# A change to a kernel

A Trainium2 kernel in Tile for eight cores. Each change is traced through the code before it is run; then its result is given, and at the end why.

## The inputs

From the reference program:

~~~python
kernel_name = 'mk_sandwich_d1_jaxref_r4_a4320f'
~~~

The reference program's inputs, by name, type and shape, before any split over the cores:

~~~text
L0_attn_x: bfloat16 [4, 1024, 256]
L0_attn_c_attn_w: bfloat16 [768, 256]
L0_attn_c_attn_b: bfloat16 [768]
L0_attn_q2l_w: bfloat16 [32, 16]
L0_attn_q2l_b: bfloat16 [32]
L0_attn_kv2l_w: bfloat16 [32, 16]
L0_attn_kv2l_b: bfloat16 [32]
L0_attn_l2o_w: bfloat16 [16, 32]
L0_attn_l2o_b: bfloat16 [16]
L0_attn_wqk_w: bfloat16 [32, 32]
L0_attn_wqk_b: bfloat16 [32]
L0_attn_cproj_w: bfloat16 [256, 256]
L0_attn_cproj_b: bfloat16 [256]
L0_ffn_w_qkv: bfloat16 [256, 768]
L0_ffn_w_o: bfloat16 [256, 256]
L0_ffn_g1: bfloat16 [256]
L0_ffn_b1: bfloat16 [256]
L0_ffn_wg: bfloat16 [256, 8]
L0_ffn_w1: bfloat16 [8, 256, 1024]
L0_ffn_bb1: bfloat16 [8, 1024]
L0_ffn_w2: bfloat16 [8, 1024, 256]
L0_ffn_bb2: bfloat16 [8, 256]
L0_ffn_g2: bfloat16 [256]
L0_ffn_b2: bfloat16 [256]
~~~

## The kernel

This version passes the check below.

~~~python
import contextlib
import ml_dtypes
import numpy as np
import concourse.bass as bass
from concourse import mybir
from concourse.kernels.custom_comms.operand import DstId, remote_transfer
from concourse.libnrt import PhysicalAddress, get_dma_mask_from_physical, logical_to_physical_core_id
BF = mybir.dt.bfloat16
F32 = mybir.dt.float32
ACT = mybir.ActivationFunctionType
ALU = mybir.AluOpType
I32 = mybir.dt.int32
AX = mybir.AxisListType
P = 128
NEG = -1.0e30
RC_MIN, RC_MAX = 1.0e-33, 1.0e30
SHIFTS = (-30.0, 0.0)
def input_shard_spec():
    return {"L0_attn_x": (("core_a", "core_b"), None, None)}
def _consts():
    bf = ml_dtypes.bfloat16
    cols, names, off = [], {}, 0
    def add(name, a):
        nonlocal off
        full = np.zeros((P, a.shape[1]), np.float32)
        full[: a.shape[0]] = a
        names[name] = (off, a.shape[0], a.shape[1])
        off += a.shape[1]
        cols.append(full)
    i = np.arange(P)
    add("ident", np.eye(P))
    add("i32rep", np.tile(np.eye(32), (1, 8)))
    isl = np.zeros((32, P))
    isl[:, 0:32] = np.eye(32)
    isl[:, 64:96] = np.eye(32)
    add("islot", isl)
    add("bm32", np.kron(np.eye(8), np.ones((16, 32))))
    for p in range(2):
        wm = np.zeros((P, P))
        ks = np.zeros((P, P))
        for s in range(2):
            h = 2 * p + s
            wm[32 * h : 32 * h + 32, 64 * s : 64 * s + 64] = 1.0
            ks[32 * h : 32 * h + 32, 64 * s : 64 * s + 32] = np.eye(32)
        add(f"wm{p}", wm)
        add(f"ks{p}", ks)
    ncrit = off
    mqk = np.where(i[None, :] <= i[:, None], 0.0, NEG)
    add("mask", mqk)
    add("ones", np.ones((P, P)))
    add("i16rep", np.tile(np.eye(16), (1, 8)))
    add("bm16", np.kron(np.eye(8), np.ones((16, 16))))
    cb = np.concatenate(cols, 1).astype(bf)
    L, T = 32, 1024
    inv = (1.0 / 10000.0 ** (np.arange(0, L, 2, dtype=np.float32) / np.float32(L))).astype(np.float32)
    fr = np.outer(np.arange(T, dtype=np.float32), inv).astype(np.float32)
    cos = np.repeat(np.cos(fr), 2, -1).T
    sin = np.repeat(np.sin(fr), 2, -1).T
    rot = np.zeros((32, 32))
    for a in range(16):
        rot[2 * a, 2 * a + 1] = -1.0
        rot[2 * a + 1, 2 * a] = 1.0
    rotT = np.kron(np.eye(4), rot.T)
    kb = np.zeros((P, 1))
    kb[32] = kb[96] = 1.0
    c4, s4 = np.tile(cos, (4, 1)), np.tile(sin, (4, 1))
    cf = np.concatenate([rotT, kb, c4[:, :512], s4[:, :512], c4[:, 512:], s4[:, 512:]], 1).astype(np.float32)
    return cb, names, ncrit, cf
def _phys(logical, node):
    return logical_to_physical_core_id(logical, node, trn_type="TRN2")
def kernel(tc, ins, outs):
    nc = tc.nc
    out = outs[0]
    cb_np, cnames, ncrit, cf_np = _consts()
    cb_d = nc.inline_tensor(cb_np, name="const_bf")
    cf_d = nc.inline_tensor(cf_np, name="const_f32")
    pid = nc.partition_id()
    hh = pid % 2
    V, S, G, PE = nc.vector, nc.scalar, nc.gpsimd, nc.tensor
    mm = PE.matmul
    with contextlib.ExitStack() as st:
        cp = st.enter_context(tc.tile_pool(name="cp", bufs=1))
        wp = st.enter_context(tc.tile_pool(name="wp", bufs=2))
        ptp = st.enter_context(tc.tile_pool(name="ptp", bufs=2))
        ps_d = st.enter_context(tc.tile_pool(name="ps_d", bufs=2, space=bass.MemoryType.PSUM))
        ps_m = st.enter_context(tc.tile_pool(name="ps_m", bufs=3, space=bass.MemoryType.PSUM))
        ps_o = st.enter_context(tc.tile_pool(name="ps_o", bufs=1, space=bass.MemoryType.PSUM))
        def psm(shape, dt=F32, name="m"):
            return ps_m.tile(shape, dt, tag="m", name=name)
        def psd(shape, dt=F32, name="d"):
            return ps_d.tile(shape, dt, tag="d", name=name)
        pss = psm
        turn = [0]
        def psr(shape, dt=F32, name="s"):
            turn[0] += 1
            return (psd if turn[0] % 5 > 2 else psm)(shape, dt, name)
        def load(shape, src, dt=BF, eng=None, name=None):
            t = cp.tile(shape, dt, name=name)
            (eng or nc.sync).dma_start(out=t[:], in_=src)
            return t
        col = lambda n: ins["L0_attn_" + n].rearrange("(n o) -> n o", o=1)
        xr = ins["L0_attn_x"][0].rearrange("(t p) c -> p t c", p=P)
        cb = cp.tile([P, cb_np.shape[1]], BF, name="cb")
        nc.sync.dma_start(out=cb[:, 0:ncrit], in_=cb_d[:, 0:ncrit])
        q2l = load([32, 16], ins["L0_attn_q2l_w"][:, :], name="q2l", eng=nc.scalar)
        kv2l = load([32, 16], ins["L0_attn_kv2l_w"][:, :], name="kv2l", eng=nc.scalar)
        x_sb = cp.tile([P, 8, 256], BF, name="x_sb")
        nc.sync.dma_start(out=x_sb[:, 0:4, :], in_=xr[:, 0:4, :])
        wqk = load([32, 32], ins["L0_attn_wqk_w"][:, :], name="wqk", eng=nc.scalar)
        C = {k: cb[0:r, o : o + n] for k, (o, r, n) in cnames.items()}
        caw = ins["L0_attn_c_attn_w"].rearrange("(j n) c -> n j c", j=3)
        wn = cp.tile([P, 3, 256], BF, name="wn")
        nc.sync.dma_start(out=wn[:], in_=caw[bass.ds(hh * 128, 128), :, :])
        cf = cp.tile([P, cf_np.shape[1]], F32, tag="late", name="cf")
        bqkv = cp.tile([P, 3], BF, name="bqkv")
        cab = ins["L0_attn_c_attn_b"].rearrange("(j n) -> n j", j=3)
        nc.scalar.dma_start(out=bqkv[:], in_=cab[bass.ds(hh * 128, 128), :])
        lb = cp.tile([32, 4], BF, name="lb")
        for j, n in enumerate(("q2l_b", "kv2l_b", "wqk_b")):
            nc.scalar.dma_start(out=lb[:, j : j + 1], in_=col(n))
        nc.sync.dma_start(out=cf[:, 0:129], in_=cf_d[:, 0:129])
        nc.sync.dma_start(out=cf[:, 129:1153], in_=cf_d[:, 129:1153])
        l2o = load([16, 32], ins["L0_attn_l2o_w"][:, :], name="l2o", eng=nc.scalar)
        nc.scalar.dma_start(out=lb[0:16, 3:4], in_=col("l2o_b"))
        nc.sync.dma_start(out=x_sb[:, 4:8, :], in_=xr[:, 4:8, :])
        nc.sync.dma_start(out=cb[:, ncrit:], in_=cb_d[:, ncrit:])
        nc.sync.dma_start(out=cf[:, 1153:2177], in_=cf_d[:, 1153:2177])
        tabs = [(cf[:, 129:641], cf[:, 641:1153]), (cf[:, 1153:1665], cf[:, 1665:2177])]
        rotT, kb1 = cf[:, 0:128], cf[:, 128:129]
        cpw = cp.tile([P, 2, 2, 128], BF, name="cpw")
        cproj = ins["L0_attn_cproj_w"].rearrange("(o p) c -> p o c", p=P)
        nc.sync.dma_start(out=cpw[:, :, 0, :], in_=cproj[:, :, bass.ds(hh * 128, 128)])
        nc.sync.dma_start(out=cpw[:, :, 1, :], in_=cproj[:, :, bass.ds((1 - hh) * 128, 128)])
        row = lambda n: ins["L0_" + n].rearrange("(o n) -> o n", o=1).to_broadcast([P, 256])
        vecs = cp.tile([P, 4, 256], BF, name="vecs")
        cpb = cp.tile([1, 512], BF, name="cpb")
        for j in range(2):
            nc.sync.dma_start(out=cpb[:, 256 * j : 256 * j + 256], in_=ins["L0_attn_cproj_b"].rearrange("(o n) -> o n", o=1))
        wqkv = ins["L0_ffn_w_qkv"].rearrange("(k p) (j n) -> p k j n", p=P, j=3)
        w2n = cp.tile([P, 2, 3, 128], BF, name="w2n")
        for k in range(2):
            nc.sync.dma_start(out=w2n[:, k], in_=wqkv[:, k, :, bass.ds(hh * 128, 128)])
        wo = cp.tile([P, 2, 256], BF, name="wo")
        nc.sync.dma_start(out=wo[:, 0, :], in_=ins["L0_ffn_w_o"][bass.ds(hh * 128, 128), :])
        nc.sync.dma_start(out=wo[:, 1, :], in_=ins["L0_ffn_w_o"][bass.ds((1 - hh) * 128, 128), :])
        for j, n in enumerate(("g1", "b1", "g2", "b2")):
            nc.sync.dma_start(out=vecs[:, j, :], in_=row("ffn_" + n))
        wg = load([P, 2, 8], ins["L0_ffn_wg"].rearrange("(k p) e -> p k e", p=P), name="wg")
        bb1n = load([64, 128], ins["L0_ffn_bb1"].rearrange("e (f p) -> (e f) p", p=P), name="bb1n")
        bb2 = load([8, 256], ins["L0_ffn_bb2"][:, :], name="bb2")
        w1 = cp.tile([P, 8, 2, 1024], BF, name="w1")
        w2 = cp.tile([P, 8, 8, 256], BF, name="w2")
        for e in range(8):
            nc.sync.dma_start(out=w1[:, e], in_=ins["L0_ffn_w1"][e].rearrange("(k p) f -> p k f", p=P))
            nc.sync.dma_start(out=w2[:, e], in_=ins["L0_ffn_w2"][e].rearrange("(k p) n -> p k n", p=P))
        nhalf = cp.tile([P, 8], F32, name="nhalf")
        G.memset(nhalf[:], -0.5)
        wqkT2 = cp.tile([32, 2, 64], BF, name="wqkT2")
        G.memset(wqkT2[:], 0.0)
        yo1 = [cp.tile([P, 512], BF, name=f"yo1_{c}") for c in range(2)]
        yo2 = [cp.tile([P, 256], BF, name=f"yo2_{c}") for c in range(2)]
        gath = nc.dram_tensor("gath", [2, 4, 512, 256], BF)
        tcc = st.enter_context(
            tc.collective(
                replica_groups=[list(range(8))],
                shared_outs=[t[:] for t in (*yo1, *yo2)] + [gath[:, :, :, :]],
                sems=6,
            )
        )
        sems = tcc.sems
        def arms(fn):
            for arm in tc.SwitchCoreId([mybir.EngineType.Pool], n=256):
                fn(arm, arm.logical % 8)
        def send(arm, rank_to, sem, src, dst):
            tgt = _phys(arm.logical - arm.logical % 8 + rank_to, arm.node_id_4)
            mask = get_dma_mask_from_physical(arm.pa.phys, tgt)
            pa = PhysicalAddress.from_phys(tgt)
            tcc.remote_dma_fused(
                [
                    remote_transfer(
                        dst_ids=[DstId(rid=pa.rid, pnc=pa.pnc)],
                        dma_engine_mask=mask,
                        remote_sem=sem.sem,
                        src=src,
                        dst=dst,
                    )
                ]
            )
            return bin(mask).count("1")
        def ln_stats(src_list, pool=False):
            n = len(src_list)
            mv = wp.tile([P, 4, 2], F32, tag="mv", bufs=4, name="mv")
            rs = wp.tile([P, 4], F32, tag="rs", bufs=4, name="rs")
            for i, s in enumerate(src_list):
                bs = wp.tile([P, 6], F32, tag="bs", bufs=4, name="bs")
                V.bn_stats(out=bs[:], in_=s)
                V.bn_aggr(out=mv[:, i, :], in_=bs[:])
            if pool:
                G.tensor_scalar(out=rs[:, 0:n], in0=mv[:, 0:n, 1], scalar1=1e-5, scalar2=None, op0=ALU.add)
                G.tensor_tensor(out=rs[:, 0:n], in0=rs[:, 0:n], in1=nhalf[:, 0:n], op=ALU.pow)
                return mv, rs
            v = wp.tile([P, 4], F32, tag="nv", name="nv")
            u = wp.tile([P, 4], I32, tag="nu", name="nu")
            w = wp.tile([P, 4], F32, tag="nw", name="nw")
            V.tensor_scalar(out=v[:, 0:n], in0=mv[:, 0:n, 1], scalar1=1e-5, scalar2=None, op0=ALU.add)
            V.tensor_scalar(out=u[:, 0:n], in0=v[:, 0:n].bitcast(I32), scalar1=1, scalar2=None, op0=ALU.logical_shift_right)
            V.tensor_scalar(out=w[:, 0:n], in0=mv[:, 0:n, 1], scalar1=1e-5, scalar2=-0.5, op0=ALU.add, op1=ALU.mult)
            V.tensor_scalar(out=rs[:, 0:n].bitcast(I32), in0=u[:, 0:n], scalar1=-1, scalar2=0x5F3759DF, op0=ALU.mult, op1=ALU.add)
            r, v, w = rs[:, 0:n], v[:, 0:n], w[:, 0:n]
            for _ in range(2):
                V.tensor_tensor(out=v, in0=r, in1=r, op=ALU.mult)
                V.tensor_tensor(out=v, in0=v, in1=w, op=ALU.mult)
                V.scalar_tensor_tensor(out=r, in0=v, scalar=1.5, in1=r, op0=ALU.add, op1=ALU.mult)
            return mv, rs
        def norm(dst, src, mv, rs, i, eng=None):
            (eng or V).tensor_scalar(out=dst, in0=src, scalar1=mv[:, i, 0:1], scalar2=rs[:, i : i + 1], op0=ALU.subtract, op1=ALU.mult)
        def trans4(dst, srcs, ps=None):
            t = (ps or psr)([P, 512], BF)
            for i, s in enumerate(srcs):
                PE.transpose(t[:, i * 128 : i * 128 + 128], s, C["ident"])
            V.tensor_copy(out=dst, in_=t[:, 0 : 128 * len(srcs)])
        xnTs = []
        def norm1_stats(c):
            return ln_stats([x_sb[:, 4 * c + i, :] for i in range(4)], pool=c == 0)
        def norm1(c, stats=None):
            mv, rs = stats or norm1_stats(c)
            xn = wp.tile([P, 4, 256], BF, tag="xn", name="xn")
            for i in range(4):
                norm(xn[:, i, :], x_sb[:, 4 * c + i, :], mv, rs, i)
            xnT = wp.tile([P, 2, 512], BF, tag="xT", name="xnT")
            for k in range(2):
                trans4(xnT[:, k, :], [xn[:, i, k * 128 : k * 128 + 128] for i in range(4)])
            xnTs.append(xnT)
        def transpose_to(dst, src, r, n):
            t = psr([P, P], BF)
            PE.transpose(t[0:n, 0:r], src, C["ident"][0:r, 0:r])
            V.tensor_copy(out=dst, in_=t[0:n, 0:r])
        def rep(src, r, n, k):
            t = cp.tile([r, k, n], BF, name=nc.make_name("rep", add_next_id=True))
            V.tensor_copy(out=t[:], in_=src.unsqueeze(1).to_broadcast([r, k, n]))
            return t
        def blk(lhs, rhs, mask, n, name):
            t = psr([P, 256])
            mm(t[:, 0:n], lhs, rhs, start=True, stop=True)
            o = cp.tile([P, n], BF, name=name)
            V.tensor_tensor(out=o[:], in0=t[:, 0:n], in1=mask, op=ALU.mult)
            return o
        wall = cp.tile([P, 4, 2, 256], BF, tag="wall", name="wall")
        def comb(j, b, n, name):
            o = wall[:, 2 * j] if n == 256 else cp.tile([P, 2, n], BF, name=name)
            r = wall[:, 2 * j + 1] if n == 256 else None
            t = psr([P, 2, 256])
            for k in range(2):
                mm(t[:, k, 0:n], wn[:, j, k * 128 : k * 128 + 128], b[:], start=True, stop=True)
            V.tensor_copy(out=o if n == 256 else o[:], in_=t[:, :, 0:n])
            if r is not None:
                tv = t[:].rearrange("p k (a two) -> p (k a) two", two=2)
                rv = r.rearrange("p k (a two) -> p (k a) two", two=2)
                S.mul(out=rv[:, :, 0], in_=tv[:, :, 1], mul=-1.0)
                S.copy(out=rv[:, :, 1], in_=tv[:, :, 0])
            return o, r
        f2 = lambda t: t[:].rearrange("p a b -> p (a b)")
        q1 = [cp.tile([P, 8, 512], BF, tag=f"q{c}", name=f"q1_{c}") for c in range(2)]
        def clear(c):
            for b in range(2):
                G.memset(q1[c][64 * b : 64 * b + 64, 1 - b : 8 : 2, :], 0.0)
        ka1 = cp.tile([P, 4, 1024], BF, name="ka1")
        va1 = cp.tile([P, 8, 8, 17], BF, name="va1")
        q2 = {}
        k2 = {}
        va2 = cp.tile([P, 8, 8, 17], BF, name="va2")
        def qk1(c, m):
            cs = slice(c * 512, c * 512 + 512)
            xnT = xnTs[c]
            for qk, (wa, wb) in enumerate(((wqT, wqTr), (wkT, wkTr))):
                ts = []
                for w, tab, bias in ((wa, tabs[c][0], ba), (wb, tabs[c][1], bb)):
                    t = psm([P, 512], name="pj")
                    for k in range(2):
                        mm(t[:], w[:, k, m * 128 : m * 128 + 128], xnT[:, k, :], start=(k == 0), stop=(k == 1))
                    tt = wp.tile([P, 512], BF, tag="rt", bufs=3, name="rt")
                    j = 2 * qk + m
                    V.scalar_tensor_tensor(out=tt[:], in0=t[:], scalar=bias[:, j : j + 1], in1=tab, op0=ALU.add, op1=ALU.mult)
                    ts.append(tt)
                if c == 0:
                    t = psd([P, 2, 512], name="pj2")
                for p in range(2):
                    w = wsp[p][:] if qk == 0 else C[f"ks{p}"]
                    o = psm([P, 512], name="pj2") if c else t[:, p, :]
                    mm(o[:] if c else o, w, ts[0][:], start=True, stop=False)
                    mm(o[:] if c else o, w, ts[1][:], start=False, stop=True)
                    if c and qk:
                        V.tensor_scalar(out=ka1[:, 2 * m + p, cs], in0=o[:], scalar1=kb1, scalar2=None, op0=ALU.add)
                    elif c:
                        for e in range(2):
                            r = slice(64 * e, 64 * e + 64)
                            V.tensor_scalar(out=q1[c][r, 4 * m + 2 * p + e, :], in0=o[r, :], scalar1=qb[r, :], scalar2=None, op0=ALU.add)
                if c:
                    continue
                if qk:
                    S.activation(out=ka1[:, 2 * m : 2 * m + 2, cs], in_=t[:], func=ACT.Identity, bias=kb1)
                else:
                    for e in range(2):
                        r = slice(64 * e, 64 * e + 64)
                        S.activation(out=q1[c][r, 4 * m + e : 4 * m + 4 : 2, :], in_=t[r], func=ACT.Identity, bias=qb[r, :])
        def v1(c):
            t = psr([P, 4, 128], name="v1")
            for i in range(4):
                for k in range(2):
                    mm(t[:, i, :], xnTs[c][:, k, i * 128 : i * 128 + 128], wvT[:, k, :], start=(k == 0), stop=(k == 1))
            V.tensor_tensor(
                out=va1[:, 4 * c : 4 * c + 4, :, 0:16],
                in0=t[:].rearrange("p i (h d) -> p i h d", d=16),
                in1=bvb[:].rearrange("p (h d) -> p h d", d=16).unsqueeze(1).to_broadcast([P, 4, 8, 16]),
                op=ALU.add,
            )
        class Attn:
            def __init__(self, q, k, va, scale, bias, shift):
                self.q, self.k, self.va, self.scale = q, k, va, scale
                self.shift = shift
                self.bias = bias
                self.yr = {}
                self.bad = {}
            def maxima(self, c, p0, nh=4):
                ng = c + 1
                for h2 in range(0, nh, 2):
                    mx = wp.tile([P, 4, 2, 2], F32, tag="mx", name="mx")
                    for i in range(4):
                        for g in range(ng):
                            n = min(512, (4 * c + i + 1) * 128 - 512 * g)
                            tl = []
                            for e in range(2):
                                j = h2 + e
                                t = pss([P, 512], name="sr")
                                tl.append(t)
                                mm(t[:, 0:n], self.q(c, p0, j, 0)[:, i * 128 : i * 128 + 128], self.k(p0, j, 0)[:, g * 512 : g * 512 + n], start=True, stop=True, skip_group_check=True)
                            for e, t in enumerate(tl):
                                if g == c:
                                    V.tensor_tensor(out=t[:, n - 128 : n], in0=t[:, n - 128 : n], in1=C["mask"], op=ALU.add)
                                V.tensor_reduce(out=mx[:, i, e, g : g + 1], in_=t[:, 0:n], axis=AX.X, op=ALU.max)
                            yield
                    nm = wp.tile([P, 4, 2], BF, tag="nm", name="nm")
                    V.tensor_reduce(out=nm[:], in_=mx[:, :, :, 0:ng], axis=AX.X, op=ALU.max, negate=True)
                    t = pss([2, 512], BF, name="nmT")
                    for i in range(4):
                        PE.transpose(t[:, i * 128 : i * 128 + 128], nm[:, i, :], C["ident"])
                    mr = wp.tile([2, 512], BF, tag="mr", name="mr")
                    V.tensor_copy(out=mr[:], in_=t[:])
                    for e in range(2):
                        nc.sync.dma_start(out=self.shift(c, p0, h2 + e), in_=mr[e : e + 1, :])
            def probs(self, c, p0, nh=4, check=True):
                va = self.va
                if c not in self.yr:
                    self.yr[c] = wp.tile([P, 4, 128], BF, tag="yr", name="yr")
                yr = self.yr[c]
                nf = 4 * c
                W = nf * 512 + 1280
                doff = [nf * 512 + o for o in (0, 512, 896, 1152)]
                po = ps_o.tile([P, 4, nh, 17], F32, tag="o", name="po")
                for h2 in range(0, nh, 2):
                    pt = ptp.tile([P, 2, 4 * 512 + 1280], BF, tag="pt", name="pt")
                    off = 0
                    groups = [[(kb, 0)] for kb in range(nf)] + [[(nf, 0)], [(nf + 1, 128)], [(nf + 2, 256), (nf + 3, 384)]]
                    for grp in groups:
                        ts = psd([P, 2, 512], name="st")
                        w = 0
                        for kb, q0 in grp:
                            n = 512 - q0
                            for e in range(2):
                                mm(
                                    ts[:, e, w : w + n],
                                    self.k(p0, h2 + e, 1)[:, kb * 128 : kb * 128 + 128],
                                    self.q(c, p0, h2 + e, 1)[:, q0:512],
                                    start=True,
                                    stop=True,
                                    skip_group_check=True,
                                )
                            w += n
                        S.activation(out=pt[:, :, off : off + w], in_=ts[:, :, 0:w], func=ACT.Exp, scale=self.scale, bias=self.bias)
                        off += w
                        yield
                    for j in range(4):
                        d = pt[:, :, doff[j] : doff[j] + 128]
                        G.affine_select(out=d, in_=d, pattern=[[0, 2], [1, 128]], compare_op=ALU.is_ge, fill=0.0, base=0, channel_multiplier=-1)
                    for e in range(2):
                        for i in range(4):
                            for kb in range(nf + i + 1):
                                o = kb * 512 + i * 128 if kb < nf else doff[kb - nf] + (i - (kb - nf)) * 128
                                mm(po[:, i, h2 + e, :], pt[:, e, o : o + 128], at(va[:, kb], 2 * p0 + h2 + e), start=(kb == 0), stop=(kb == nf + i))
                rc = wp.tile([P, 4, nh], F32, tag="rc", name="rc")
                V.reciprocal(out=rc[:], in_=po[:, :, :, 16])
                if check:
                    bad = self.bad[c, p0] = wp.tile([P, 4 * nh], BF, tag="bad", bufs=4, name="bad")
                    b1 = wp.tile([P, 4 * nh], BF, tag="bad1", name="bad1")
                    r = rc[:].rearrange("p i h -> p (i h)")
                    V.tensor_scalar(out=b1[:], in0=r, scalar1=RC_MIN, scalar2=None, op0=ALU.is_lt)
                    V.scalar_tensor_tensor(out=bad[:], in0=r, scalar=RC_MAX, in1=b1[:], op0=ALU.is_gt, op1=ALU.add)
                V.tensor_tensor(
                    out=yr[:, :, bass.ds(p0 * 32, 16 * nh)].rearrange("p i (h d) -> p i h d", d=16),
                    in0=po[:, :, :, 0:16],
                    in1=rc[:].unsqueeze(3).to_broadcast([P, 4, nh, 16]),
                    op=ALU.mult,
                )
        shc = cp.tile([P, 2], F32, name="shc")
        for j in range(2):
            G.memset(shc[:, j : j + 1], SHIFTS[j])
        def at(ap, i):
            return ap[:, i, :] if isinstance(i, int) else ap[:, bass.ds(i, 1), :].rearrange("p o n -> p (o n)")
        def shift1(c, p0, j):
            b = 64 * (j % 2) + 32
            return at(q1[c][b : b + 1], 2 * p0 + j)
        rows2 = lambda j, e: slice(32 * j, 32 * j + 16 + e)
        A1 = Attn(
            lambda c, p0, j, e: at(q1[c], 2 * p0 + j), lambda p0, j, e: at(ka1, p0 + j // 2), va1,
            float(32.0**-0.5), shc[:, 0:1], shift1,
        )
        A2 = Attn(
            lambda c, p0, j, e: q2[c][rows2(j, e), p0 // 2, :], lambda p0, j, e: k2[0][rows2(j, e), p0 // 2, :], va2,
            0.25, shc[:, 1:2], None,
        )
        def staged2(c, p0):
            n = 512 * (c + 1)
            hg = bass.ds(p0 // 2, 1)
            qs = wp.tile([64, 512], BF, tag="qs", bufs=1, name="qs")
            ks = wp.tile([64, 1024], BF, tag="ks", bufs=1, name="ks")
            def copy(rows):
                V.tensor_copy(out=qs[:].unsqueeze(1), in_=q2[c][rows, hg, :])
                V.tensor_copy(out=ks[:, 0:n].unsqueeze(1), in_=k2[0][rows, hg, 0:n])
            with tc.If(p0 % 2 == 0) as low:
                copy(slice(0, 64))
            with low.Else():
                copy(slice(64, 128))
            a = Attn(
                lambda c, p0, j, e: qs[rows2(j, e), :], lambda p0, j, e: ks[rows2(j, e), :], va2,
                0.25, shc[:, 1:2], lambda c, p0, j: qs[32 * j + 16 : 32 * j + 17, :],
            )
            a.yr = A2.yr
            return a
        x1o = cp.tile([P, 2, 2, 256], F32, name="x1o")
        late = {}
        M = {}
        def mid_send(c):
            yr = A1.yr[c]
            yT = wp.tile([P, 512], BF, tag="yT", name="yT")
            trans4(yT[:], [yr[:, i, :] for i in range(4)], psm)
            zs = []
            for i2 in range(2):
                t = (pss if c else psm)([P, 2, 256], name="z")
                mm(t[:].rearrange("p i n -> p (i n)"), C["ones"][0:1, :], cpb[:], start=True, stop=True, skip_group_check=True)
                zs.append(t)
            cnt = []
            arms(lambda arm, r: cnt.append(send(arm, r ^ 1, sems[c], yT[:], yo1[c][:])))
            tcc.wait_inc(sems[c], cnt[0], acquire=[yo1[c][:]])
            M[c] = (zs, yT)
        def norm4(c, dst, src, mv, rs):
            for i in range(4):
                norm(dst[:, i, :], src[i], mv, rs, i)
        def mid_ln(c):
            zt, yT = M[c]
            x1 = wp.tile([P, 4, 256], F32, tag="x1", bufs=1, name="x1")
            xb = wp.tile([P, 4, 256], BF, tag="xn", name="xb")
            zs = []
            for i in range(4):
                z = zt[i // 2][:, i % 2, :]
                j = slice(i * 128, i * 128 + 128)
                mm(z, yT[:, j], cpT[:, 0, :], start=False, stop=True, skip_group_check=True)
                mm(z, yo1[c][:, j], cpT[:, 1, :], start=False, stop=True, skip_group_check=True)
                zs.append(z)
            mv, rs = ln_stats(zs, pool=True)
            for i in (1, 3, 0, 2):
                norm(x1[:, i, :], zs[i], mv, rs, i)
                (G if i % 2 else V).tensor_tensor(out=x1[:, i, :], in0=x1[:, i, :], in1=x_sb[:, 4 * c + i, :], op=ALU.add)
            x1s = [x1[:, i, :] for i in range(4)]
            mv, rs = ln_stats(x1s, pool=True)
            norm4(c, xb, x1s, mv, rs)
            nc.sync.dma_start(out=x1o[:, c], in_=x1[:, bass.ds(hh * 2, 2), :])
            M[c] = xb
        def mid_qk(c):
            cs = slice(c * 512, c * 512 + 512)
            xb = M[c]
            xT = wp.tile([P, 2, 512], BF, tag="xT", name="xT")
            for k in range(2):
                trans4(xT[:, k, :], [xb[:, i, k * 128 : k * 128 + 128] for i in range(4)], psm)
            q2[c] = cp.tile([P, 2, 512], BF, tag=f"q{c}", name=f"q2_{c}")
            if c == 0:
                k2[0] = cp.tile([P, 2, 1024], BF, tag="wall", name="ka2")
            for j, dst in ((0, q2[c][:]), (1, k2[0][:, :, cs])):
                for m in range(2):
                    t = (pss if c else psm)([P, 512], name="q2")
                    for k in range(2):
                        mm(t[:], w2s[:, k, j, 4 * m : 4 * m + 4, :].rearrange("p h d -> p (h d)"), xT[:, k, :], start=(k == 0), stop=(k == 1))
                    if j:
                        V.tensor_scalar(out=dst[:, m, :], in0=t[:], scalar1=kb2[:], scalar2=None, op0=ALU.add)
                    else:
                        S.copy(out=dst[:, m, :], in_=t[:])
            M[c] = xT
        def mid_v(c):
            xT = M[c]
            t = psm([P, 4, 128], name="v2")
            for i in range(4):
                for k in range(2):
                    mm(t[:, i, :], xT[:, k, i * 128 : i * 128 + 128], w2n[:, k, 2, :], start=(k == 0), stop=(k == 1))
            V.tensor_copy(out=va2[:, 4 * c : 4 * c + 4, :, 0:16], in_=t[:].rearrange("p i (h d) -> p i h d", d=16))
        def mid_hs(c):
            if c == 0:
                late["hs"] = cp.tile([P, 2, 2, 256], F32, tag="late", name="hs")
            mv, rs = ln_stats([x1o[:, c, i, :] for i in range(2)])
            for i in range(2):
                norm(late["hs"][:, c, i, :], x1o[:, c, i, :], mv, rs, i)
        flag = cp.tile([1, 4], mybir.dt.int32, name="flag")
        def verify(n, A, c):
            t = psm([1, 32], name="nb")
            o = 0
            for p0 in range(4):
                b = A.bad.get((c, p0))
                if b is not None:
                    n_ = b.shape[1]
                    mm(t[:, o : o + n_], C["ones"][:, 0:1], b[:], start=True, stop=True)
                    o += n_
            V.tensor_reduce(out=flag[:, n : n + 1], in_=t[:], axis=AX.X, op=ALU.max)
        def guard(n, A, c):
            v = nc.values_load(flag[0:1, n : n + 1], min_val=0, max_val=256)
            with tc.If(v > 0):
                with tc.For_i(0, 4) as p0:
                    a = A if A is A1 else staged2(c, p0)
                    run(a.maxima(c, p0, 2), a.probs(c, p0, 2, check=False))
        hT = cp.tile([P, 2, 512], BF, name="hT")
        wt = cp.tile([P, 4, 8], F32, name="wt")
        gates = {}
        def post(c):
            yr = A2.yr[c]
            hs = late["hs"]
            yT = wp.tile([P, 512], BF, tag="yT", name="yT")
            trans4(yT[:], [yr[:, i, :] for i in range(4)], psm)
            cnt = []
            def fn(arm, r):
                o = 256 * (1 - r % 2)
                cnt.append(send(arm, r ^ 1, sems[2 + c], yT[:, o : o + 256], yo2[c][:]))
            arms(fn)
            own = wp.tile([P, 256], BF, tag="own", name="own")
            nc.sync.dma_start(out=own[:], in_=yT[:, bass.ds(hh * 256, 256)])
            tcc.wait_inc(sems[2 + c], cnt[0], acquire=[yo2[c][:]])
            for i in range(2):
                t = psm([P, 512], name="o")
                mm(t[:, 0:256], own[:, i * 128 : i * 128 + 128], wo[:, 0, :], start=True, stop=False)
                mm(t[:, 0:256], yo2[c][:, i * 128 : i * 128 + 128], wo[:, 1, :], start=False, stop=True)
                V.tensor_tensor(out=hs[:, c, i, :], in0=t[:, 0:256], in1=hs[:, c, i, :], op=ALU.add)
            mv, rs = ln_stats([hs[:, c, i, :] for i in range(2)], pool=(c == 1))
            lg = wp.tile([P, 2, 8], F32, tag="lg", name="lg")
            em = wp.tile([P, 2, 8], F32, tag="em", name="em")
            gates[c] = (lg, em)
            for i in range(2):
                h = hs[:, c, i, :]
                V.scalar_tensor_tensor(out=h, in0=h, scalar=mv[:, i, 0:1], in1=vecs[:, 0, :], op0=ALU.subtract, op1=ALU.mult)
                V.scalar_tensor_tensor(out=h, in0=h, scalar=rs[:, i : i + 1], in1=vecs[:, 1, :], op0=ALU.mult, op1=ALU.add)
                hb = wp.tile([P, 2, 256], BF, tag="hb", name="hb")
                V.tensor_copy(out=hb[:, 0, :], in_=h)
                V.tensor_tensor(out=hb[:, 1, :], in0=h, in1=hb[:, 0, :], op=ALU.subtract)
                q = (2 * c + i) * 128
                t = psm([P, 2, 2, 128], BF)
                for a in range(2):
                    for k in range(2):
                        PE.transpose(t[:, a, k, :], hb[:, a, k * 128 : k * 128 + 128], C["ident"])
                V.tensor_copy(out=hT[:, :, q : q + 128], in_=t[:, 0])
                hl = wp.tile([P, 2, 128], BF, tag="hl", name="hl")
                V.tensor_copy(out=hl[:], in_=t[:, 1])
                t = psm([P, 8])
                for k in range(2):
                    mm(t[:], hT[:, k, q : q + 128], wg[:, k, :], start=(k == 0), stop=False)
                for k in range(2):
                    mm(t[:], hl[:, k, :], wg[:, k, :], start=False, stop=(k == 1))
                V.tensor_copy(out=lg[:, i, :], in_=t[:])
                m8 = wp.tile([P, 8], F32, tag="m8", name="m8")
                V.max(out=m8[:], in_=lg[:, i, :])
                nm1 = wp.tile([P, 1], F32, tag="nm1", name="nm1")
                V.tensor_scalar(out=nm1[:], in0=m8[:, 0:1], scalar1=m8[:, 1:2], scalar2=-0.5, op0=ALU.add, op1=ALU.mult)
                V.tensor_scalar(out=em[:, i, :], in0=lg[:, i, :], scalar1=m8[:, 1:2], scalar2=0.5, op0=ALU.is_ge, op1=ALU.mult)
                V.tensor_scalar(out=lg[:, i, :], in0=lg[:, i, :], scalar1=nm1[:], scalar2=None, op0=ALU.add)
        def gate(c):
            hs = late["hs"]
            lg, em = gates[c]
            e = wp.tile([P, 2, 8], F32, tag="e", name="e")
            S.activation(out=e[:], in_=lg[:], func=ACT.Tanh)
            V.scalar_tensor_tensor(out=wt[:, 2 * c : 2 * c + 2, :], in0=e[:], scalar=1.0, in1=em[:], op0=ALU.add, op1=ALU.mult)
            for i in range(2):
                h = hs[:, c, i, :]
                w_ = wt[:, 2 * c + i, :]
                wb = wp.tile([P, 8], BF, tag="wb", name="wb")
                V.tensor_copy(out=wb[:], in_=w_)
                t = pss([8, P], BF)
                PE.transpose(t[:], wb[:], C["ident"])
                wT = wp.tile([8, P], BF, tag="wT", name="wT")
                V.tensor_copy(out=wT[:], in_=t[:])
                t = pss([P, 256])
                mm(t[:], wT[:], bb2[:], start=True, stop=True)
                V.tensor_tensor(out=h, in0=t[:], in1=h, op=ALU.add)
        def steps(g, n):
            for _ in range(n):
                next(g, None)
        def run(*gens):
            for g in gens:
                for _ in g:
                    pass
        def merge(a, b, na, nb):
            live = [(a, na), (b, nb)]
            while live:
                for g, n in list(live):
                    for _ in range(n):
                        if next(g, live) is live:
                            live.remove((g, n))
                            break
        def chain(*gens):
            for g in gens:
                yield from g
        def once(*fns):
            for fn in fns:
                fn()
                yield
        with tc.manual_schedule(engines={mybir.EngineType.PE, mybir.EngineType.DVE, mybir.EngineType.Pool}):
            clear(0)
            rq = rep(q2l[:], 32, 16, 8)
            rk = rep(kv2l[:], 32, 16, 8)
            bq = blk(f2(rq), C["i32rep"], C["bm32"], 256, "bq")
            stats = norm1_stats(0)
            clear(1)
            bk = blk(f2(rk), C["i32rep"], C["bm32"], 256, "bk")
            wqT, wqTr = comb(0, bq, 256, "wqT")
            wkT, wkTr = comb(1, bk, 256, "wkT")
            norm1(0, stats)
            wqkT = cp.tile([32, 32], BF, name="wqkT")
            transpose_to(wqkT[:], wqk[:], 32, 32)
            V.tensor_copy(out=wqkT2[:, :, 0:32], in_=wqkT[:].unsqueeze(1).to_broadcast([32, 2, 32]))
            ba = cp.tile([P, 4], F32, name="ba")
            bb = cp.tile([P, 4], F32, name="bb")
            t = psr([P, 8])
            for qk, b in enumerate((bq, bk)):
                for m in range(2):
                    j = 2 * qk + m
                    mm(t[:, j : j + 1], b[:, m * 128 : m * 128 + 128], bqkv[:, qk : qk + 1], start=True, stop=False)
                    mm(t[:, j : j + 1], C["i32rep"][:, 0:128], lb[:, qk : qk + 1], start=False, stop=True)
            V.tensor_copy(out=ba[:], in_=t[:, 0:4])
            t = psr([P, 8])
            mm(t[:, 0:4], rotT, ba[:], start=True, stop=True)
            V.tensor_copy(out=bb[:], in_=t[:, 0:4])
            wsp = [blk(C["i32rep"][:, 0:128], f2(wqkT2), C[f"wm{p}"], 128, f"wsp{p}") for p in range(2)]
            qb = cp.tile([P, 1], F32, name="qb")
            t = psr([P, 8])
            mm(t[:, 0:1], C["islot"], lb[:, 2:3], start=True, stop=True)
            V.tensor_copy(out=qb[:], in_=t[:, 0:1])
            qk1(0, 0)
            stats = norm1_stats(1)
        g = A1.probs(0, 0)
        steps(g, 2)
        l2oT = cp.tile([32, 16], BF, name="l2oT")
        transpose_to(l2oT[:], l2o[:], 16, 32)
        rlo = rep(l2oT[:], 32, 16, 8)
        bv = blk(f2(rk), f2(rlo), C["bm16"], 128, "bv")
        wvT, _ = comb(2, bv, 128, "wvT")
        bvrow = cp.tile([1, 128], BF, name="bvrow")
        t = psr([P, P])
        mm(t[0:1, :], bqkv[:, 2:3], bv[:], start=True, stop=False)
        mm(t[0:1, :], lb[:, 1:2], f2(rlo), start=False, stop=False)
        mm(t[0:1, :], lb[0:16, 3:4], C["i16rep"], start=False, stop=True)
        V.tensor_copy(out=bvrow[:], in_=t[0:1, :])
        t = psr([P, P])
        mm(t[:], C["ones"][0:1, :], bvrow[:], start=True, stop=True)
        bvb = cp.tile([P, 128], F32, name="bvb")
        V.tensor_copy(out=bvb[:], in_=t[:])
        G.memset(va1[:, :, :, 16], 1.0)
        v1(0)
        norm1(1, stats)
        qk1(0, 1)
        run(g)
        qk1(1, 0)
        v1(1)
        run(A1.probs(0, 2))
        verify(0, A1, 0)
        g = A1.probs(1, 0)
        steps(g, 3)
        qk1(1, 1)
        run(g)
        w2s = cp.tile([P, 2, 2, 8, 32], BF, name="w2s")
        G.memset(w2s[:], 0.0)
        G.memset(va2[:, :, :, 16], 1.0)
        for j in range(2):
            tc.keep_in_program_order(V.tensor_copy(out=w2s[:, :, j, :, 0:16], in_=w2n[:, :, j, :].rearrange("p k (h d) -> p k h d", d=16)))
        kb2 = cp.tile([P, 1], F32, name="kb2")
        kbi = cp.tile([P, 4], F32, name="kbi")
        G.iota(kbi[:], pattern=[[-32, 4]], base=-16, channel_multiplier=1, allow_small_or_imprecise_dtypes=True)
        V.tensor_scalar(out=kbi[:], in0=kbi[:], scalar1=0.0, scalar2=None, op0=ALU.is_equal)
        V.tensor_reduce(out=kb2[:], in_=kbi[:], axis=AX.X, op=ALU.add)
        cpT = cp.tile([P, 2, 256], BF, name="cpT")
        for k in range(2):
            trans4(cpT[:, k, :], [cpw[:, o, k, :] for o in range(2)])
        bb1 = cp.tile([P, 8, 8], BF, name="bb1")
        transpose_to(bb1[:].rearrange("p e f -> p (e f)"), bb1n[:], 64, 128)
        res = cp.tile([P, 2, 2, 256], BF, tag="wall", name="res")
        H1 = {}
        def up(c, e):
            h1 = H1[c, e] = wp.tile([P, 8, 256], BF, tag="h1", bufs=3, name="h1")
            for f4 in range(0, 8, 4):
                t = psd([P, 4, 256], name="e1")
                for f in range(4):
                    for k in range(2):
                        mm(t[:, f, :], w1[:, e, k, (f4 + f) * 128 : (f4 + f) * 128 + 128], hT[:, k, c * 256 : c * 256 + 256], start=(k == 0), stop=(k == 1))
                for f in range(4):
                    S.activation(out=h1[:, f4 + f, :], in_=t[:, f, :], func=ACT.Gelu_apprx_tanh, bias=bb1[:, e, f4 + f : f4 + f + 1])
        def down(c, e, ps=None):
            acc = late["hs"][:, c]
            h1 = H1.pop((c, e))
            te = (ps or pss)([P, 2, 256], name="e2")
            for i in range(2):
                t = te[:, i, :]
                for f in range(8):
                    mm(t, h1[:, f, i * 128 : i * 128 + 128], w2[:, e, f, :], start=(f == 0), stop=(f == 7))
                V.scalar_tensor_tensor(out=acc[:, i, :], in0=t, scalar=wt[:, 2 * c + i, e : e + 1], in1=acc[:, i, :], op0=ALU.mult, op1=ALU.add)
        def moe(c, experts):
            for e in experts:
                up(c, e)
                down(c, e)
        cnt = {}
        def tail(c):
            for i in range(2):
                a = late["hs"][:, c, i, :]
                mv, rs = ln_stats([a], pool=True)
                V.scalar_tensor_tensor(out=a, in0=a, scalar=mv[:, 0, 0:1], in1=vecs[:, 2, :], op0=ALU.subtract, op1=ALU.mult)
                V.scalar_tensor_tensor(out=a, in0=a, scalar=rs[:, 0:1], in1=vecs[:, 3, :], op0=ALU.mult, op1=ALU.add)
                mv, rs = ln_stats([a], pool=True)
                V.tensor_scalar(out=a, in0=a, scalar1=mv[:, 0, 0:1], scalar2=None, op0=ALU.subtract)
                V.scalar_tensor_tensor(out=res[:, c, i, :], in0=a, scalar=rs[:, 0:1], in1=x1o[:, c, i, :], op0=ALU.mult, op1=ALU.add)
            def fin(arm, r):
                dst = gath[c, r // 2, (r % 2) * 256 : (r % 2) * 256 + 256, :].rearrange("(t p) n -> p t n", p=P)
                cnt[r] = send(arm, 0, sems[4 + c], res[:, c], dst)
            arms(fin)
        def store(c):
            with tc.If(pid == 0):
                tcc.wait_inc(sems[4 + c], sum(cnt.values()), acquire=[gath[c]])
                for b in range(4):
                    nc.sync.dma_start(
                        out=out[b, c * 512 : c * 512 + 512, :].rearrange("(p x) n -> p (x n)", p=P),
                        in_=gath[c, b].rearrange("(p x) n -> p (x n)", p=P),
                    )
        guard(0, A1, 0)
        mid_send(0)
        g = A1.probs(1, 2)
        steps(g, 2)
        mid_ln(0)
        steps(g, 5)
        mid_qk(0)
        mid_v(0)
        run(g)
        verify(1, A1, 1)
        mid_hs(0)
        guard(1, A1, 1)
        mid_send(1)
        g = A2.probs(0, 0)
        steps(g, 2)
        mid_ln(1)
        run(g)
        run(A2.probs(0, 2))
        verify(2, A2, 0)
        mid_qk(1)
        mid_v(1)
        guard(2, A2, 0)
        mid_hs(1)
        with tc.manual_schedule(engines={mybir.EngineType.Activation}):
            run(A2.probs(1, 0))
            post(0)
            run(A2.probs(1, 2))
            verify(3, A2, 1)
            gate(0)
            up(0, 0)
            down(0, 0)
        guard(3, A2, 1)
        with tc.manual_schedule(engines={mybir.EngineType.Activation}):
            post(1)
            moe(0, range(1, 8))
            gate(1)
            moe(1, range(8))
        tail(0)
        store(0)
        tail(1)
        store(1)
~~~

## The check

Each version is built for the chip and then run in the instruction-level simulator with its race detector on. The run must end, and the outputs must be finite and agree with the reference within bounds. A version can fail by a data race, a semaphore race, a deadlock, NaN or inf, wrong values, a read of memory that it has not written, or a refusal by the build. The simulator fills memory that was never written with NaN and refuses most reads of bytes that still belong to an earlier tile. Tile gives a tile its slot at its first write; tiles of one tag take their slots in the order in which the code first writes them, while other ready work may be reordered; a deadlock over slots is found when the kernel is built. The race detector takes semaphore waits and drains, with what follows from them, as order. Queue order serves between TensorE's matmuls and transposes, except in the row-tile case below; on another engine it does not order a compute instruction's write after an earlier compute instruction's read, whatever the distance. It also counts as data races, when nothing orders them, two engines on one PSUM bank and 32-partition quadrant, reads included; two matmuls from different row tiles of one tiling mode into one bank and quadrant; and two Pool instructions in which different Q7 cores both read or both write the same 16 partitions, the cores being counted from each operand's start partition. A wait on an engine's compute instruction covers its earlier compute instructions. Most reads of SBUF or PSUM bytes last written under another tensor's name are refused, padding included.

## Change 1, to the kernel above

~~~diff
--- before.py
+++ after.py
@@ -221,7 +221,7 @@
             V.tensor_copy(out=dst, in_=t[:, 0 : 128 * len(srcs)])
         xnTs = []
         def norm1_stats(c):
-            return ln_stats([x_sb[:, 4 * c + i, :] for i in range(4)], pool=c == 0)
+            return ln_stats([x_sb[:, 4 * c + i, :] for i in range(4)], pool=True)
         def norm1(c, stats=None):
             mv, rs = stats or norm1_stats(c)
             xn = wp.tile([P, 4, 256], BF, tag="xn", name="xn")
@@ -650,7 +650,8 @@
             qk1(0, 0)
             stats = norm1_stats(1)
         g = A1.probs(0, 0)
-        steps(g, 2)
+        steps(g, 3)
+        qk1(0, 1)
         l2oT = cp.tile([32, 16], BF, name="l2oT")
         transpose_to(l2oT[:], l2o[:], 16, 32)
         rlo = rep(l2oT[:], 32, 16, 8)
@@ -668,9 +669,8 @@
         V.tensor_copy(out=bvb[:], in_=t[:])
         G.memset(va1[:, :, :, 16], 1.0)
         v1(0)
+        run(g)
         norm1(1, stats)
-        qk1(0, 1)
-        run(g)
         qk1(1, 0)
         v1(1)
         run(A1.probs(0, 2))
~~~

### Trace

1. The diff, in order.
 - `norm1_stats`: `pool=c == 0` becomes `pool=True`. For c=1 the rsqrt moves from the VectorE Newton lines (tags nv, nu, nw) to two Pool lines on `mv`, `rs`, `nhalf`.
 - `steps(g, 2)` becomes `steps(g, 3)`: one more score group through tag "d" and into `pt`.
 - `qk1(0, 1)` moves ahead of the l2o/bv/wvT work: tags m, d and rt; writes `q1[0]` and `ka1`.
 - `run(g)` moves ahead of `norm1(1, stats)`; `qk1(0, 1)` leaves its old place.

2. Are the Pool lines for c=1 legal? `G.tensor_scalar(out=rs[:, 0:n], in0=mv[:, 0:n, 1]...)` has n=4, and `mv` and `rs` are SBUF fp32 from `wp`. `nhalf` is [P, 8], fully memset to -0.5, and `nhalf[:, 0:n]` takes 4 columns. No PSUM operand appears, so the Trainium skill's rule that GpSimd cannot touch PSUM is met. `bn_aggr` writes `mv[:, i, :]` for i=0..3, so the read variances exist.

3. Can different Q7 cores clash there? The two Pool lines start at partition 0 on all operands, so core k serves 16k..16k+15 in both, and the in-place `rs` stays on its own core. `clear(1)` precedes them with memsets starting at partitions 0 and 64, and those write `q1[1]`. No clash between the two Pool lines.

4. Do `mv` and `rs` survive until `norm1(1, stats)`? Both tags have bufs=4. stats(0) takes the first slot, stats(1) the second. Between the two places stand `probs`, `qk1`, `blk`, `comb` and `v1`, none of which calls `ln_stats`. The values are held. The value is (var+1e-5)^-0.5, the same quantity the Newton lines approximated, so the numbers stay within rounding of the earlier ones.

5. Where does `steps(g, 3)` stop? For c=0, nf=0 and groups are [(0,0)], [(1,128)], [(2,256),(3,384)], widths 512, 384, 256+128=384; offsets 0, 512, 896, end 1280. The third `next` returns at the yield after the third exp, before `affine_select` and before the `va` matmuls. So `va1` is not read yet, and `po` is not yet written. The third group reads heads 0 and 1 of `q1[0]` and `ka1[:, 0]`, written by `qk1(0, 0)` with m=0. Complete.

6. Does `qk1(0, 1)` find its inputs? It reads `xnTs[0]`, `wqT`, `wqTr`, `wkT`, `wkTr`, `ba`, `bb`, `wsp`, `qb`, `tabs[0]`, `kb1` and `C["ks0"]`/`C["ks1"]`. All are written inside the first manual block or loaded by DMA before. Nothing from l2o, bv or norm1(1) is used. It writes heads 4..7 of `q1[0]` and `ka1[:, 2:4, 0:512]`.

7. Does this collide with suspended `g`? The rest of `g` (h2=2) reads heads 2, 3 and `ka1[:, 1]`, since `p0 + j // 2` = 0+1. Disjoint from the new writes. Heads 4..7 are first read by `A1.probs(0, 2)`, still after.

8. Can slots lock? Tag d (two slots, two banks each) now has first writes ts0, ts1, ts2, pj2 (q), pj2 (k), then the `psr` ones. Each of the ts and pj2 tiles is evacuated by the exp or Identity activation directly following it, with no need of a later tile. Tag m (three) sees two `pj` per half, each read by its own `scalar_tensor_tensor`; rt (three) holds two at a time. `qk1` and `probs` never call `psr`, so the `turn` sequence is unchanged. Code order itself is a feasible order with at most two live in any of these tags, so no cycle arises.

9. Is `run(g)` early enough served? The PV matmuls read `va1[:, 0:4]`, columns 0..16. Column 16 comes from `G.memset(va1[:, :, :, 16], 1.0)`, columns 0..15 from `v1(0)`; both stand before `run(g)`. `po` takes the single ps_o bank and is released after `yr` is written; the next `po` is in `probs(0, 2)`. `ptp` has two slots for the two `pt` tiles.

10. Is `norm1(1)` late for any reader? `xnTs[1]` is appended before `qk1(1, 0)` and `v1(1)`. `xnTs[0]` keeps index 0, and the xT tag has two slots. `qk1(0, 1)` and `v1(0)` are both earlier, so both readers come before any third xT tile.

11. Forecast: no fault found. The riskiest access is the PV read of `va1` in the moved `run(g)`, closed by `v1(0)` directly above it; a clash of different Q7 cores between the two lines of the Pool rsqrt is ruled out by equal start partitions, and its values are held by the four `rs` slots. The version should pass.

Verdict before the run: it passes the check (chance of passing: 93 in 100).

### Result

The version passed the check.

## Why change 1 passed

A near version read memory that it had not written, or went out of bounds:

~~~text
concourse.bass_interp.WorkerFailure: Worker process crashed during simulation: 1 (exit code 1), 2 (exit code 1), 3 (exit code 1), 4 (exit code 1), 5 (exit code 1), 6 (exit code 1), 7 (exit code 1), 8 (exit code 1)
Worker 1 raised RuntimeError: Attempt to read data for sbuf tensor va1_202 (id: 36) accessed memory that's uninitialized
(The other workers' errors are in this exception's `raised`, and on stderr.)
~~~

From that version to this one:

~~~diff
--- before.py
+++ after.py
@@ -651,5 +651,5 @@
             stats = norm1_stats(1)
         g = A1.probs(0, 0)
-        steps(g, 5)
+        steps(g, 3)
         qk1(0, 1)
         l2oT = cp.tile([32, 16], BF, name="l2oT")
~~~

The place that could break is the first read of `va1`. `probs` is a generator that yields after each exp. For c=0, nf=0, so there are three groups and three yields per pass of `for h2 in range(0, nh, 2)`. The `affine_select` lines and the matmuls on `at(va[:, kb], 2 * p0 + h2 + e)` stand after the third yield.

`steps(g, 3)` stops at that yield, before any `va1` read. `G.memset(va1[:, :, :, 16], 1.0)` writes column 16 and `v1(0)` writes columns 0 to 15 of blocks 0 to 3. The moved `run(g)` stands right after them.

The near version has `steps(g, 5)`. Its fourth `next` runs the PV matmuls of heads 0 and 1, then the first group of h2=2; the fifth runs the second group. All that comes before the l2o and `bv` work, so `va1` had no writer yet, and all eight workers stopped; worker 1's message names `va1_202`. The message names only the tensor, but the PV matmul line in `probs` is the only line in the code that reads `va1`.

The deciding rule comes from the code and the message: dependencies follow code order, so a read issued before its writer waits for nothing. The original kernel's `steps(g, 2)` stopped one yield earlier still.

On a chip. No chip run of this version is shown, and a pass in the simulator leaves that open.

The trace in hindsight. The forecast was right. Step 5 decided it: it placed the third `next` at the yield after the third exp, ahead of the `va` matmuls. Step 9 completed it with the memset and `v1(0)` standing before the moved `run(g)`. The recount agrees: widths 512, 384 and 384 sum to 1280, heads 4..7 belong to m=1, and heads 2 and 3 use `ka1[:, 1]`. The pass settles, for the simulator, the Pool rsqrt for c=1 and the slot order in tags d and m.

To carry over. When a step count on a suspended generator changes, count its yields against the code between them, and check that each tensor read before the stopping yield already has its writer earlier in code order.
